# A change to a kernel

A Trainium2 kernel in raw Bass. Each change is traced through the code before it is run; then its result is given, and at the end why.

## The inputs

From the reference program:

~~~python
kernel_name = 'mk_gnn_ffn_d1_gnn_r32_88c1e4'
~~~

The reference program's inputs, by name, type and shape:

~~~text
x: float32 [3125, 256]
src: int32 [53125]
dst: int32 [53125]
L0_gnn_weight: float32 [256, 256]
L0_gnn_bias: float32 [256]
L0_ffn_U_i: float32 [256, 256]
L0_ffn_V_i: float32 [256, 256]
L0_ffn_b_i: float32 [256]
L0_ffn_U_f: float32 [256, 256]
L0_ffn_V_f: float32 [256, 256]
L0_ffn_b_f: float32 [256]
L0_ffn_U_c: float32 [256, 256]
L0_ffn_V_c: float32 [256, 256]
L0_ffn_b_c: float32 [256]
L0_ffn_U_o: float32 [256, 256]
L0_ffn_V_o: float32 [256, 256]
L0_ffn_b_o: float32 [256]
~~~

## The kernel

This version passes the check below. Parts that the changes do not touch are left out, as marked.

~~~python
from contextlib import ExitStack
import concourse.bass as bass
from concourse import mybir
F32 = mybir.dt.float32
I32 = mybir.dt.int32
U32 = mybir.dt.uint32
F16 = mybir.dt.float16
ALU = mybir.AluOpType
ACT = mybir.ActivationFunctionType
AX_X = mybir.AxisListType.X
P = 128
EPS = 1e-5
# ... lines 13 to 18 left out
HIDDEN = 24
# ... lines 20 to 23 left out
def kernel_body(nc, x, src, dst, dst_src, w_gnn, b_gnn, U_i, V_i, b_i, U_c, V_c, b_c, U_o, V_o, b_o, out):
# ... lines 25 to 65 left out
    with ExitStack() as ctx:
# ... lines 67 to 95 left out
        before = early(EDGE_ROWS, -(-ROW_PARTS * NW // 2), F16)[:, 0:ROW_PARTS * NW].rearrange("p (q w) -> p q w", q=ROW_PARTS)
# ... lines 97 to 117 left out
        LATE_KEYS = (3, 5)
# ... lines 119 to 146 left out
        iota = sb("iota", [P, P, 2], F16)
# ... lines 148 to 192 left out
        bank = [ps(f"bank{i}", [P, 512]) for i in range(8)]
        ps_count = [bank[2], bank[3], bank[4]]
        ps_sum = [bank[0], bank[1]]
        EARLY_SUMS = 8
        def sum_bank(turn):
            return bank[7] if turn == 0 else ps_sum[turn % 2]
        ps_zT = bank[5]
        ps_early = bank[7]
        ps_g = [bank[0], bank[1]]
        ps_x = [bank[2], bank[3]]
        ps_out = [bank[4], bank[6], bank[7]]
        ps_one = bank[5]
# ... lines 205 to 217 left out
        def edges_at(a, b):
            slot = a if b == 0 else 2 * ((b - 1) % 2) + a
            return bank[7][:, slot * P:(slot + 1) * P]
# ... lines 221 to 271 left out
        zT_hi = sem("zT_hi")
        zT_ready = sem("zT_ready")
        line_ps = sem("line_ps")
# ... lines 275 to 374 left out
        FIRST_LATER = (12, 11, 8)
        FIRST_GATES, FIRST_GATES_STEP, FIRST_TURN_LATER = 99, 4, 3
        LAST_AT = {FINISH_AT: (561, 580, 605, 630), NORM_AT: (575, 587, 622, 632), TURN_AT: (576, 588, 625, 635),
                   HIGH_AT: (577, 588, 625, 637), LOW_AT: (579, 589, 626, 634)}
        PLACES_END = 650
        def block_at(w, place):
            last = LAST_AT[place]
            if w in last:
                return BLOCKS - len(last) + last.index(w)
            if place != FINISH_AT:
                for b, later in enumerate(FIRST_LATER):
                    if w == b * BLOCKS + place + later:
                        return b
            b, rest = divmod(w - place, BLOCKS)
            first = 0 if place == FINISH_AT else len(FIRST_LATER)
            return b if rest == 0 and first <= b < BLOCKS - len(last) else None
        ROUND = 3.0 * 2.0 ** 22
        PAIRS = 11
        BATCHES = [(TB * b, TB * b + TB) for b in range(PAIRS)] + [(b, b + 1) for b in range(TB * PAIRS, BLOCKS)]
        UNITS = MT // 2
        def batch_of(b):
            return (b // TB, b % TB) if b < TB * PAIRS else (b - PAIRS * (TB - 1), 0)
        def out_group(w):
            g, i = divmod(w, WINDOWS)
            return (g * OUTS + i // HOT_WINDOWS, i % HOT_WINDOWS,
                    i % HOT_WINDOWS == HOT_WINDOWS - 1 or i == WINDOWS - 1)
        LAST_GATES = {PAIRS - 1: (580, 582, 584), PAIRS: (593, 595, 597), PAIRS + 1: (629, 630, 631),
                      PAIRS + 2: (640, 641, 642)}
        LAST_GATES_OUT = {PAIRS - 1: (581, 583, 585), PAIRS: (595, 596, 599), PAIRS + 1: (630, 631, 632),
                          PAIRS + 2: (639, 641, PLACES_END)}
        def gates_at(w, out=False):
            last = LAST_GATES_OUT if out else LAST_GATES
            def place(b, j1, u):
                if b in last:
                    return last[b][u]
                at = FIRST_GATES + FIRST_GATES_STEP * u if b == 0 else (j1 - 1) * BLOCKS + GATES_AT + GATES_STEP * u
                return at + (1 if out else 0)
            return [(b, (j0, j1), u) for b, (j0, j1) in enumerate(BATCHES) for u in range(UNITS)
                    if w == place(b, j1, u)]
        E_SEED, E_PRODUCTS, E_GATE, E_OUT, E_OUT_GATE, E_TANH, E_CELL, E_STATE = 1, 7, 8, 13, 14, 17, 18, 25
        E_LOW = 26
        LATE = 20
        LATE_O = bank[3]
        def late_parts(seed, products, gate, cell, state, **other):
            places = {E_SEED: seed, E_PRODUCTS: products, E_GATE: gate, E_CELL: cell, E_OUT: products,
                      E_OUT_GATE: gate, E_TANH: cell + 1, E_STATE: state, E_LOW: state + 1}
            return places | ({E_OUT: other["out"], E_OUT_GATE: other["out_gate"], E_TANH: other["tanh"]} if other else {})
        LATE_PARTS = {20: late_parts(571, 577, 578, 581, 585),
                      21: late_parts(586, 592, 593, 594, 596),
                      22: late_parts(594, 597, 599, 599, 601),
                      23: late_parts(601, 607, 608, 608, 612),
                      24: late_parts(633, 633, 636, 636, 641, out=636, out_gate=638, tanh=640)}
        LOW_PRODUCTS = 634
        BITS_LATE = 520
        BITS_FULL = 638
        def early_turn(w, part):
            for t in range(1, HIDDEN + 1):
                if t >= LATE:
                    at = LATE_PARTS[t][part]
                else:
                    at = (t + 3) * BLOCKS + 5 + part
                    if t == LATE - 1 and part == E_STATE:
                        at -= 4
                    if t == 1 and part < E_STATE:
                        at += FIRST_TURN_LATER
                if w == at:
                    return t
            return 0
        def early_cols(t):
            n = CHUNKS - 1 if ends_round(t) else CHUNKS
            return slice(0, n), slice(CHUNKS - n, CHUNKS)
        def z_by_pool(j):
            return j >= 11 and j % 2 == 1 or j >= 20
        def zs_pool(j):
            return sum(z_by_pool(u) for u in range(j + 1))
        def low_by_dve(t):
            return t >= CATCH_UP - 3
        def lows_dve(t):
            return sum(low_by_dve(u) for u in range(t + 1))
        def lows_act(t):
# ... lines 455 to 461 stand in the diff
        assert len(HOTS_OF) == BLOCKS and sum(HOTS_OF) == OUTS
        def first_hots(j):
            return range(sum(HOTS_OF[:max(0, min(j, BLOCKS))]), sum(HOTS_OF[:max(0, min(j + 1, BLOCKS))]))
        CATCH_UP = 20
        LINES_END = BLOCKS + 2
        def lines_at(j):
            if j < CATCH_UP:
                return range(max(0, j - 2), max(0, j - 1))
            return range(j - 2 if j == CATCH_UP else j - 1, min(j, BLOCKS))
        def first_counts(j):
            return first_hots(j - HOTS_LATER)
        def windows_of(k):
            g, i = divmod(k, OUTS)
            return g * WINDOWS + min(HOT_WINDOWS * i, WINDOWS)
        def early_bank(t, m0):
            return LATE_O if t >= LATE and m0 > 0 else ps_early
        def gates_bank(unit):
            return bank[4] if unit >= PAIRS * UNITS and unit < len(BATCHES) * UNITS and unit % 2 == 0 else bank[6]
        def tiles_of(eng, one):
            one(0, 0)
            with eng.Fori(0, (EDGE_COLS - 3) // 2) as i:
                one(i * 2 + 1, 1)
                one(i * 2 + 2, 0)
            one(EDGE_COLS - 2, 1)
            one(EDGE_COLS - 1, 0)
        def uv_scale(n, u):
            return w_scale[:, 1 + u:2 + u] if n == 1 else w_half[:, u:u + 1]
        uv_parts = [(n, u, w, w16) for u, (w, w16) in enumerate(((U_sb, U16), (V_sb, V16))) for n in range(3)]
        def where_far(eng, general_blocks, rounds, outputs, first=None):
            eng.wait_ge(far_ready, 1)
            with eng.If(eng.value_load(far_i[0:1, 0:1], min_val=0, max_val=1) > 0):
                if first:
                    first()
                with eng.If(eng.value_load(open_i[0:1, 0:1], min_val=0, max_val=1) > 0):
                    general_blocks()
                if rounds:
                    with eng.Fori(0, CHUNKS) as r:
                        rounds(r * STEPS + POST, r + 1)
                if outputs:
                    outputs()
        block = ctx.enter_context(nc.Block())
        @block.sync
        def _(sp):
            x_steps = x.rearrange("(c t) d -> c t d", t=STEPS)
            x1_steps = x1_dram.rearrange("(c t) d -> c t d", t=STEPS)
            out_steps = out.rearrange("(c t) d -> c t d", t=STEPS)
            dst_by_rows = dst.rearrange("(r c) -> r c", c=EDGE_COLS)
            for p0, p1 in SPLIT:
                sp.dma_start(dst_rows[p0:p1, :], dst_by_rows[p0:p1, :]).then_inc(dst_rows_in, 16)
            def load_x(c):
                js = slice(c * X_CHUNK, (c + 1) * X_CHUNK)
                for p0, p1 in SPLIT:
                    sp.dma_start(x_sb[p0:p1, js, :], x_steps[p0:p1, js, :]).then_inc(x_in[c], 16)
            load_x(0)
            load_x(1)
            sp.wait_ge(rows_known, 1)
            load_x(2)
            sp.wait_ge(win_edges_in[0], 16)
            for c in range(3, BLOCKS // X_CHUNK):
                load_x(c)
            for in_ in win_edges_in:
                sp.wait_ge(in_, 16)
            for n, (U, V, b) in enumerate(((U_i, V_i, b_i), (U_c, V_c, b_c), (U_o, V_o, b_o))):
                sp.dma_start(U_sb[:, :, n, :], U.rearrange("(a p) h -> p a h", p=P)).then_inc(weights_in, 16)
                sp.dma_start(V_sb[:, :, n, :], V.rearrange("(a p) h -> p a h", p=P)).then_inc(weights_in, 16)
                with nc.allow_non_contiguous_dma("bias columns"):
                    sp.dma_start(gb[:, n, :], b.rearrange("(a p) -> p a", p=P)).then_inc(weights_in, 16)
            sp.wait_ge(later_set, LATER)
            sp.wait_ge(line_low_act, lows_act(BLOCKS - 1))
            sp.wait_ge(line_low_dve, lows_dve(BLOCKS - 1))
            sp.dma_start(h_dram.rearrange("(j p) f -> p j f", p=NB), line).then_inc(line_stored, 16)
            def store_x1(g):
                ts = slice(RUN * ORDER_S[g], RUN * (ORDER_S[g] + 1))
                sp.dma_start(x1_steps[:, ts, :], x_sb[:, ts, :]).then_inc(x1_stored, 16)
            for g in range(GROUPS_S):
                sp.wait_ge(x1_ready, RUN * (g + 1))
                store_x1(g)
            def store_out(t0, t1, done):
                for p0, p1 in SPLIT:
                    sp.dma_start(out_steps[p0:p1, t0:t1, :], x_sb[p0:p1, t0:t1, :]).then_inc(done, 16)
# ... lines 542 to 565 left out
        def _(pool):
            later = list(range(FIRST_GROUP, GROUPS_S))
            n_later = len(later)
            nc.gpsimd.iota(row_thr[:, 0:n_later * CHUNKS], pattern=[[RUN, n_later], [STEPS, CHUNKS]],
                           base=RUN * FIRST_GROUP, channel_multiplier=0,
                           allow_small_or_imprecise_dtypes=True).then_inc(iotas, 1)
            nc.gpsimd.iota(row_thr[:, n_later * CHUNKS:NW], pattern=[[RUN, GROUPS_S - n_later], [STEPS, CHUNKS]],
                           base=0, channel_multiplier=0, allow_small_or_imprecise_dtypes=True).then_inc(iotas, 1)
            nc.gpsimd.iota(col_thr[:, 0:n_later], pattern=[[RUN, n_later]], base=RUN * FIRST_GROUP,
                           channel_multiplier=STEPS, allow_small_or_imprecise_dtypes=True).then_inc(iotas, 1)
            nc.gpsimd.iota(col_thr[:, n_later:GROUPS_S], pattern=[[RUN, GROUPS_S - n_later]], base=0,
# ... lines 577 to 584 left out
            nc.gpsimd.iota(iota[:, :, :], pattern=[[1, P], [0, 2]], base=0, channel_multiplier=0,
# ... lines 586 to 605 left out
            for b in range(WIN_BATCHES):
                pool.wait_ge(starts_known, 1 + [b < b1 for b0, b1 in KEY_ROUNDS].index(True))
                to = win_edges[:, b, :, :] if b < LATE_KEYS[0] else late_win[:, b - LATE_KEYS[0], :, :]
                pool.indirect_dma_start(
                    to.rearrange("p e a -> p (e a)"), None, dst_src,
# ... lines 611 to 643 left out
            def early_old_part(t):
                if t == 1:
                    pool.wait_ge(e_start, 2)
                elif t >= SHARP:
# ... lines 648 to 719 left out
        def _(act):
            act.dma_start(w_sb[:, 0:DH * D].rearrange("p (d h) -> p d h", d=DH),
                          w_gnn.rearrange("(a p) h -> p a h", p=P)).then_inc(w_in, 16)
            with nc.allow_non_contiguous_dma("bias to every partition"):
# ... lines 724 to 735 left out
            def copy_keys(n):
                act.wait_ge(edges_ps, n + 1)
                for b in range(*KEY_ROUNDS[n]):
                    slot = 0 if b == 0 else 2 * ((b - 1) % 2)
                    nc.scalar.activation(
                        kp[:, b * OUTS:(b + 1) * OUTS, :, :].rearrange("p k a g -> p a k g"),
                        bank[7][:, slot * P:(slot + 2) * P].rearrange("p (a k g) -> p a k g", a=2, g=HOT_WINDOWS),
                        ACT.Copy).then_inc(keys_ready, 1)
            def line_high(t):
                act.wait_ge(line_ps, t + 1)
                nc.scalar.activation(line[:, t, D:2 * D], bank[t % 2][0:NB, 0:D], ACT.Copy).then_inc(line_hi, 1)
            def line_low(t):
                act.wait_ge(line_left, lows_act(t))
                nc.scalar.activation(line[:, t, 0:D], bank[t % 2][0:NB, 0:D], ACT.Copy).then_inc(line_low_act, 1)
# ... lines 750 to 776 left out
            for j in range(LINES_END):
# ... lines 778 to 785 left out
                if j < BLOCKS:
# ... lines 787 to 789 left out
                    nc.scalar.activation(zT[:, j % 3, 0, :, :],
                                         bank[5 + j % 2][:, 0:DH * NB].rearrange("p (d n) -> p d n", d=DH),
# ... lines 792 to 817 left out
            def early_seed(t, m0, m1):
# ... lines 819 to 824 left out
                elif t == LATE:
# ... lines 826 to 837 left out
            def early_tanh(t):
                of, to = early_cols(t)
# ... lines 840 to 842 left out
                nc.scalar.activation(tc_w[:, :, of], c_st[:, c_after(t), :, to], ACT.Tanh, scale=0.5).then_inc(e_tc, 1)
# ... lines 844 to 910 left out
                                     scale=gate_scale).then_inc(o_gate[q], 1)
            def cell_tanh(q, turn, c, c0, c1):
                act.wait_ge(c_ready[q], turn)
                nc.scalar.activation(tc[:, q, :, 0:c1 - c0], c_st[:, c, :, c0:c1], ACT.Tanh,
                                     scale=0.5).then_inc(tc_ready[q], 1)
            act.wait_ge(bits_set, 1)
            act.wait_ge(gx_ready, MT * len(BATCHES) - 2)
            seed_ig(0, at_gx(HIDDEN + 1))
            gates_out(BLOCKS - 1, 1)
            act.wait_ge(gx_ready, MT * len(BATCHES))
            seed_o(0, at_gx(HIDDEN + 1))
            seed_ig(1, at_gx(HIDDEN + 1))
            act.wait_ge(e_gate, 2 * HIDDEN)
            seed_o(1, at_gx(HIDDEN + 1))
            for t in range(HIDDEN + 1, DONE + 1):
                n = t - HIDDEN
                def next_ig(q):
                    if t < DONE:
                        act.wait_ge(ig_gate[q], n)
                        seed_ig(q, at_gx(t + 1))
                def tanh_c(q):
                    cell_tanh(q, n, c_after(t), *cols_after(t, q))
                for q in range(2):
                    gate_ig(q, n)
                    gate_o(q, n)
                    next_ig(q)
                    if t < DONE:
                        act.wait_ge(o_gate[q], n)
                        seed_o(q, at_gx(t + 1))
                    tanh_c(q)
            def general_block(j):
                act.wait_ge(z2T_ps, BLOCKS + j + 1)
                nc.scalar.activation(z2T[:, 0, 0, :, 0, :],
                                     ps_zT[:, 0:DH * NB].rearrange("p (d n) -> p d n", d=DH),
                                     ACT.Copy).then_inc(z2T_hi, 1)
                for u in range(UNITS):
                    gates_out(ORDER.index(j), 1)
            def general_blocks():
                for j in range(BLOCKS):
                    general_block(j)
                act.wait_ge(gx_ready, MT * (len(BATCHES) + BLOCKS))
                act.wait_ge(bits_set, 2)
            def run_round(done, starts):
                def seed(q, s, turn):
                    act.wait_ge(ig_gate[q], turn - 1)
                    act.sem_inc(waits_passed)
                    seed_ig(q, s)
                    act.wait_ge(o_gate[q], turn - 1)
                    act.sem_inc(waits_passed)
                    seed_o(q, s)
                def gates(q, c, turn):
                    gate_ig(q, turn)
                    gate_o(q, turn)
                    cell_tanh(q, turn, c, *COLS[q])
                first = STEPS - RUN * FIRST_GROUP
                for q in range(2):
                    seed(q, first, done + 1)
                gates(0, 1, done + 1)
                for i in range(1, RUN * FIRST_GROUP):
                    turn = done + (1 + i)
                    seed(0, first + i, turn)
                    gates(1, i % RUN, turn - 1)
                    seed(1, first + i, turn)
                    gates(0, (i + 1) % RUN, turn)
                with act.Fori(FIRST_GROUP, GROUPS_S) as s:
                    for r in range(RUN):
                        turn = s * RUN + (done + (1 + r))
                        seed(0, s * RUN + (r - RUN * FIRST_GROUP), turn)
                        gates(1, r, s * RUN + (done + r))
                        seed(1, s * RUN + (r - RUN * FIRST_GROUP), turn)
                        gates(0, (r + 1) % RUN, turn)
                gates(1, 0, done + STEPS)
            where_far(act, general_blocks, run_round, None)
        @block.tensor
        def _(pe):
            pe.wait_ge(col_set, 1)
            for k in range(ROW_PARTS):
                pe.wait_ge(before_ready, k + 1)
                for b in range(WIN_BATCHES):
                    mm = nc.tensor.matmul(bank[7][0:WIN_ROWS, b:b + 1], before[:, k, b * WIN_ROWS:(b + 1) * WIN_ROWS],
# ... lines 991 to 999 stand in the diff
                for n in range(n0, n1):
                    mm = nc.tensor.transpose(to[0:1, (n - n0) * P:(n - n0 + 1) * P], w_max[:, n:n + 1], ident[:, :])
                mm.then_inc(w_max_turned, 1)
            def spread_tops(n0, n1, to, times):
                pe.wait_ge(w_max_one, times)
                nc.tensor.matmul(to[:, 2 * P:2 * P + n1 - n0], ones_row[:, :], w_one[:, n0:n1], start=True, stop=True
                                 ).then_inc(w_max_all, 1)
            pe.wait_ge(consts, CONSTS)
            pe.wait_ge(hot_pads, 1)
            turn_tops(0, 1, bank[4], 1)
            keep_busy(WARM_TOPS)
            spread_tops(0, 1, bank[4], 1)
            keep_busy(WARM_FIRST)
            def turn_keys(n):
                b0, b1 = KEY_ROUNDS[n]
                pe.wait_ge(edges_placed, n + 1)
                if n:
                    pe.wait_ge(keys_ready, b0)
                if KEY_ROUNDS[n] == LATE_KEYS:
                    pe.wait_ge(late_pads, 1)
                for b in range(b0, b1):
                    for a in (PART, KEY):
                        mm = nc.tensor.transpose(edges_at(a, b), edge_columns(a, b), ident[:, :])
                mm.then_inc(edges_ps, 1)
            def count(w):
                group, pos, _ = out_group(w)
                if pos == 0:
                    pe.wait_ge(hot_ready, group + 1)
                if pos == 0 and group >= 3:
                    pe.wait_ge(counted, group - 2)
                ring, g = group % RING, pos
                nc.tensor.matmul(ps_count[group % 3][:, pos * KEYS:(pos + 1) * KEYS],
                                 hots[:, ring, 0, g // 2, :, g % 2], hots[:, ring, 1, g // 2, 0:KEYS, g % 2],
                                 start=True, stop=True).then_inc(count_ps, 1)
            def sums(turn, s):
                of = counts[turn // RUN % 2][:, turn % RUN, s, :]
                nc.tensor.matmul(sum_bank(turn)[:, 0:D + 1], of, line[:, s, D:2 * D + 1],
                                 start=(s == 0), stop=False, skip_group_check=True)
                return nc.tensor.matmul(sum_bank(turn)[:, 0:D], of, line[:, s, 0:D],
                                        start=False, stop=(s == BLOCKS - 1), skip_group_check=True)
            for j in range(LINES_END):
                if j < BLOCKS:
                    if z_by_pool(j):
                        pe.wait_ge(z_pool, zs_pool(j))
                    else:
                        pe.wait_ge(z_ready, j + 1 - zs_pool(j))
                    if j >= 2:
                        pe.wait_ge(zT_ready, j - 1)
                    for d in range(DH):
                        mm = nc.tensor.transpose(bank[5 + j % 2][:, d * NB:(d + 1) * NB],
                                                 z[:, j % 4, d * P:(d + 1) * P], ident[0:NB, 0:NB])
                    mm.then_inc(zT_ps, 1)
                for k in first_counts(j):
                    for w in range(windows_of(k), windows_of(k + 1)):
                        count(w)
                for t in lines_at(j):
                    pe.wait_ge(zT_ready, t + 1)
                    if t == 0:
                        pe.wait_ge(later_set, 4)
                        pe.wait_ge(w_split, 1)
                        pe.wait_ge(b_split, 1)
                    if t >= 2 and low_by_dve(t - 2):
                        pe.wait_ge(line_low_dve, lows_dve(t - 2))
                    elif t >= 2:
                        pe.wait_ge(line_low_act, lows_act(t - 2))
                    nc.tensor.matmul(bank[t % 2][0:NB, 0:D], ones16[:, :], b16[:, :], start=True, stop=False)
                    parts = [(d, w_part, z_part) for w_part, z_part in PRODUCTS for d in range(DH)]
                    for n, (d, w_part, z_part) in enumerate(parts):
                        mm = nc.tensor.matmul(bank[t % 2][0:NB, 0:D], zT[:, t % 3, z_part, d, :],
                                              W16[:, w_part, d, :], start=False, stop=(n == len(parts) - 1))
                    mm.then_inc(line_ps, 1)
                for t in lines_at(j - 1):
                    if not low_by_dve(t):
                        pe.wait_ge(line_hi, t + 1)
                        nc.tensor.matmul(bank[t % 2][0:NB, 0:D], minus_one[:, :], line[:, t, D:2 * D], start=False,
                                         stop=True, skip_group_check=True).then_inc(line_left, 1)
                if j in TURN_KEYS:
# ... lines 1077 to 1082 stand in the diff
                    pe.wait_ge(later_set, LATER)
                    pe.wait_ge(line_low_act, lows_act(EARLY_SUMS - 1))
                    pe.wait_ge(line_low_dve, lows_dve(EARLY_SUMS - 1))
                    for s in range(EARLY_SUMS):
                        sums(0, s)
            def turn_z2(t):
                pe.wait_ge(z2_ready, t + 1)
                if t >= 1:
                    pe.wait_ge(z2T_ready, t)
                for d in range(DH):
                    mm = nc.tensor.transpose(ps_zT[:, d * NB:(d + 1) * NB], z2[:, t % 2, d * P:(d + 1) * P],
                                             ident[0:NB, 0:NB])
                mm.then_inc(z2T_ps, 1)
            tile = 0
            def gates_x(n_blocks, buf, turned):
                nonlocal tile
                pe.wait_ge(z2T_hi, turned)
                if tile == 0:
                    pe.wait_ge(uv_split, 3)
                at_unit = tile // 2
                if tile >= 2:
                    pe.wait_ge(gx_ready, tile - (2 if gates_bank(at_unit) is not gates_bank(at_unit - 1) else 0))
                if at_unit == PAIRS * UNITS + 1:
                    pe.wait_ge(counted, GROUPS_S * OUTS)
                at_bank = gates_bank(at_unit)
                for n, (w_part, z_part) in enumerate(PRODUCTS):
                    if z_part == 1:
                        pe.wait_ge(z2T_ready, turned)
                    for half in range(2):
                        m = (tile + half) % MT
                        for d in range(DH):
                            mm = nc.tensor.matmul(at_bank[:, half * TB * NB:half * TB * NB + n_blocks * NB],
                                                  U16[:, w_part, d, m * P:(m + 1) * P],
                                                  z2T[:, buf, z_part, d, 0:n_blocks, :].rearrange("p s k -> p (s k)"),
                                                  start=(n + half + d == 0), stop=(n == len(PRODUCTS) - 1 and d == DH - 1),
                                                  skip_group_check=True)
                tile += 2
                mm.then_inc(gx_ps, 1)
            def early_products(t, m0, m1):
                pe.wait_ge(e_seed, 2 * t - (1 if m0 == 0 else 0))
                if m0 == 0:
                    if t == 1:
                        pe.wait_ge(e_start, 2)
                    else:
                        pe.wait_ge(e_hi, t - 1)
                if t == SHARP:
                    pe.wait_ge(uv_split, 6)
                whole_ig = t == FULL and m0 == 0
                parts = PRODUCTS[:1] if t < SHARP else PRODUCTS[:2] if t < FULL or whole_ig else PRODUCTS
                for v_part, h_part in parts:
                    mm = early_product(early_bank(t, m0), m0, m1, v_part, h_part)
                if not whole_ig:
                    mm.then_inc(e_ps, 1)
            def early_product(to, m0, m1, v_part, h_part):
                for m in range(m0, m1):
                    for d in range(HH):
                        mm = nc.tensor.matmul(to[:, (m - m0) * CHUNKS:(m - m0 + 1) * CHUNKS],
                                              V16[:, v_part, d, m * P:(m + 1) * P], h16[:, h_part, d, :], start=False,
                                              stop=(d == HH - 1), skip_group_check=True)
                return mm
            def early_low():
                pe.wait_ge(e_lo, 1)
                early_product(ps_early, 0, 2 * HH, *PRODUCTS[2]).then_inc(e_ps, 1)
            def set_bits(have=()):
                for q, (c0, c1) in enumerate(COLS):
                    for to, m in ((ps_g[q], 2 * HH), (ps_x[q], HH)):
                        if any(to is b for b in have):
                            continue
                        mm = nc.tensor.matmul(to[:, 0:m * (c1 - c0)], V16[:, 0, 0, 0:P],
                                              V16[:, 0, 0, 0:m * (c1 - c0)], start=True, stop=True)
                mm.then_inc(bits_set, 1)
            for w in range(PLACES_END):
                if w + WINDOWS < NW:
                    count(w + WINDOWS)
                if w == 26:
                    turn_tops(1, 3, ps_zT, 2)
                if w == 45:
                    spread_tops(1, 3, ps_zT, 2)
                if w == TURN_LATE_KEYS:
                    turn_keys(len(TURN_KEYS))
# ... lines 1163 to 1205 left out
            def multiply(q, m0, m1, to, part, last):
# ... lines 1207 to 1209 left out
                for m in range(m0, m1):
                    for d in range(HH):
                        mm = nc.tensor.matmul(
                            to[:, m % (2 * HH) * n:(m % (2 * HH) + 1) * n], V16[:, v_part, d, m * P:(m + 1) * P],
# ... lines 1214 to 1300 left out
        def _(dve):
# ... lines 1302 to 1316 left out
            def floor_of(to, t, n):
                link(nc.vector.tensor_scalar(to, t, 1.0 / n, -(n - 1) / (2.0 * n), ALU.mult, ALU.add))
                rounded(to)
# ... lines 1320 to 1424 left out
            def one_hots(k):
# ... lines 1426 to 1431 left out
                nc.vector.tensor_tensor(hots[:, k % RING, :, :, 0:KEYS, :].rearrange("p a h n g -> p (a h) n g"),
                                        iota[:, 0:KEYS, :].unsqueeze(1).to_broadcast(of),
                                        pairs.unsqueeze(2).to_broadcast(of), ALU.is_equal).then_inc(hot_ready, 1)
            rows_ps = bank[7][0:WIN_ROWS, 0:WIN_BATCHES]
# ... lines 1436 to 1443 left out
            top(0, 1, bank[4], 1)
            chunk_stats(2, 3)
            scales(0, 1, 6, bank[4], 1)
# ... lines 1447 to 1452 left out
            def zT_low(t):
                dve.wait_ge(zT_hi, t + 1)
                nc.vector.tensor_tensor(zT[:, t % 3, 1, :, :],
                                        bank[5 + t % 2][:, 0:DH * NB].rearrange("p (d n) -> p d n", d=DH),
                                        zT[:, t % 3, 0, :, :], ALU.subtract).then_inc(zT_ready, 1)
            def line_low(t):
                dve.wait_ge(line_hi, t + 1)
                nc.vector.tensor_tensor(line[:, t, 0:D], bank[t % 2][0:NB, 0:D], line[:, t, D:2 * D],
# ... lines 1461 to 1545 left out
            def count_covered():
                def key_test(to, value, op):
                    link(nc.vector.tensor_scalar(to.rearrange("p (k g) -> p k g", g=HOT_WINDOWS), kp[:, :, KEY, :],
# ... lines 1549 to 1560 left out
            def early_cell(t):
# ... lines 1562 to 1567 left out
                of, to = early_cols(t)
                nc.vector.scalar_tensor_tensor(out=c_st[:, c_after(t), :, to], in0=hc_w[:, :, of], scalar=0.5,
                                               in1=ig_w[:, :, of], op0=ALU.mult, op1=ALU.add).then_inc(e_c, 1)
            def early_state(t):
                dve.wait_ge(e_tc, t)
                of, to = early_cols(t)
                state = nc.vector.scalar_tensor_tensor(out=h16[:, 0, :, to], in0=gate_w[:, 2 * HH:MT, of], scalar=1.0,
# ... lines 1575 to 1582 left out
            def early_exact(t):
                if t == HIDDEN:
                    dve.wait_ge(line_stored, 16)
                to = h_after(t) if t == HIDDEN else h_start[:, :, :]
                nc.vector.scalar_tensor_tensor(out=to, in0=gate_w[:, 2 * HH:MT, :], scalar=1.0, in1=tc_w,
# ... lines 1588 to 1592 left out
                nc.vector.tensor_tensor(h16[:, 1, :, :], to, h16[:, 0, :, :], ALU.subtract).then_inc(e_lo, 1)
# ... lines 1594 to 1639 left out
            def state(q, to, n):
                return nc.vector.scalar_tensor_tensor(out=to, in0=gate[:, q, 2 * HH:MT, 0:n], scalar=1.0,
# ... lines 1642 to 1708 left out
            for t in range(HIDDEN + 1, DONE + 1):
# ... lines 1710 to 1714 left out
                for q in range(2):
# ... lines 1716 to 1718 left out
                    elif q == 1 and t < DONE:
# ... lines 1720 to 1744 left out
            def general_block(j):
                link(nc.vector.tensor_scalar(g_rel, g_key, -float(j * P), None, ALU.add))
                def one(e, b):
# ... lines 1748 to 1751 left out
                    nc.vector.tensor_scalar(g_hot[:, b, :], iota[0:EDGE_ROWS, :, 0], g_rel[:, bass.ds(e, 1)], None,
# ... lines 1753 to 1838 left out
~~~

## The check

Each version is built for the chip and then run in the instruction-level simulator with its race detector on. The run must end, and the outputs must be finite and agree with the reference within bounds. A version can fail by a data race, a semaphore race, a deadlock, NaN or inf, wrong values, a read of memory that it has not written, or a refusal by the build. The simulator fills memory that was never written with NaN and refuses most reads of bytes that still belong to an earlier tile.

## Change 1, to the kernel above

~~~diff
--- before.py
+++ after.py
@@ -455,7 +455,7 @@
             return t + 1 - lows_dve(t)
         PLACE_KEYS, TURN_KEYS = (4, 12), (5, 14)
         HOTS_FROM, HOTS_LATER = 6, 3
-        WARM_TOPS, WARM_FIRST, WARM_EACH = 8, 21, 1
+        WARM_TOPS, WARM_FIRST, WARM_EACH, WARM_END = 8, 21, 1, 15
         HOTS_AHEAD = 3
         FIRST_HOTS = OUTS + HOTS_AHEAD
         HOTS_OF = [0] * HOTS_FROM + [2, 1, 1, 1, 2, 2, 1] + [2] * 11 + [0]
@@ -991,9 +991,9 @@
                                           ones_col[0:EDGE_ROWS, 0:1], start=(k + b == 0), stop=(k == ROW_PARTS - 1),
                                           skip_group_check=True)
             mm.then_inc(before_ps, 1)
-            def keep_busy(n):
+            def keep_busy(n, to=bank[3][:, 0:2 * P]):
                 for _ in range(n):
-                    nc.tensor.matmul(bank[3][:, 0:2 * P], iota[:, :, 0], iota[:, :, :].rearrange("p n g -> p (n g)"),
+                    nc.tensor.matmul(to, iota[:, :, 0], iota[:, :, :].rearrange("p n g -> p (n g)"),
                                      start=True, stop=True)
             def turn_tops(n0, n1, to, times):
                 pe.wait_ge(w_max_ready, times)
@@ -1077,6 +1077,8 @@
                     turn_keys(TURN_KEYS.index(j))
                 if j < HOTS_FROM + HOTS_LATER:
                     keep_busy(WARM_EACH)
+                elif j < WARM_END:
+                    keep_busy(WARM_EACH, bank[5 + j % 2][:, 2 * P:4 * P])
                 if j == LINES_END - 1:
                     pe.wait_ge(counted, OUTS)
                     pe.wait_ge(keys_ready, KEY_ROUNDS[len(TURN_KEYS) - 1][1])
~~~

### Trace

1. The diff, hunk by hunk.
 - Constants: `WARM_END = 15` is added beside `WARM_EACH = 1`.
 - `keep_busy(n, to=bank[3][:, 0:2 * P])`: the destination becomes a parameter, and the default is the old destination.
 - In the `for j in range(LINES_END)` loop of the tensor queue: for `j` from HOTS_FROM + HOTS_LATER = 9 to 14, one matmul goes to `bank[5 + j % 2][:, 2 * P:4 * P]`, columns 256 to 511 of banks 6 (odd j) and 5 (even j), all 128 partitions, with `start=True, stop=True`. No semaphore is added.

2. Operand legality. `iota[:, :, 0]` is [128,128] F16 with a step of two, and the moving operand is 256 columns of F16; both are unchanged. The output is 256 fp32 columns, bytes 1024 to 2047 of one 2 KiB bank. The default argument is evaluated at the `def`, after `bank` exists. iota is written by Pool, and the earlier `keep_busy(WARM_TOPS)` follows `pe.wait_ge(consts, CONSTS)` on the same queue, so the source was already being read.

3. What lives in banks 5 and 6 at that time? `nc.tensor.transpose(bank[5 + j % 2][:, d * NB:(d + 1) * NB], z[...], ident[0:NB, 0:NB])` writes DH*NB columns on 128 partitions. DH and NB have left-out definitions. `bank[5 + j % 2][:, 0:DH * NB]` is read by ACT (the zT high copy) and by DVE (`zT_low`). Bytes are disjoint if DH*NB <= 256; in `gates_x` the half offset TB*NB with DH chunks gives no direct bound, but an overlap would have to be weighed with the order.

4. Trip j = 9. PE waits for z and `zT_ready >= 8`, meaning zT_low of t = 7 is finished, so bank 6 is free. It transposes into bank 6 (5 + 9 % 2 = 6), and `mm.then_inc(zT_ps, 1)` lets ACT read bank 6. Next come the counts, then `lines_at(9)` = range(7, 8), t = 7: `pe.wait_ge(zT_ready, 8)`, already met. Then `lines_at(8)` = range(6, 7): `line_hi >= 7` if ACT does that low part. Then `keep_busy(1, bank[6][:, 256:512])`.

5. Is anything between the transposes of j = 9 and this matmul waiting for ACT's and DVE's reads of block 9? Those reads signal zT_hi and then zT_ready = 10. The greatest zT_ready wait issued on PE by the end of trip 9 is 8. The line_hi wait is for t = 6, which comes from line_ps 7, long before block 9's copy. Hence nothing in the printed lines holds the matmul until the copy is done.

6. ACT reads `bank[5 + j % 2][:, 0:DH * NB]` after zT_ps reaches j + 1, on the very bank the new matmul writes. The Trainium skill's PSUM page states that a TensorE write and a ScalarE or VectorE access to one bank and 32-partition quadrant at the same time is a PSUM_COLLISION, disjoint columns included. Both accesses span all partitions. So column separation does not close this.

7. Could ACT order be transitive through another wait? For j = 9, `first_counts(9)` is `first_hots(6)` with HOTS_OF[6] = 2, k = 0, 1; `count` waits `hot_ready >= group + 1`. That is a DVE increment in `one_hots`. If DVE issued `one_hots` after zT_low(9), the wait would carry the order; that DVE loop is left out. But the transposes' z wait comes before the transposes themselves; HOTS_AHEAD = 3 makes DVE write hots ahead, not behind. `turn_keys` occurs at j = 14 only (`TURN_KEYS = (5, 14)`), waiting `edges_placed >= 2` and `keys_ready >= b0`, neither for block 14's reads.

8. Trip j = 12: transposes go to bank 5, with zT_ready >= 11, so block 10's reads there are over. `lines_at(12)` is t = 10, waiting zT_ready >= 11; line lows concern banks 0 and 1. Then the matmul writes bank 5 while ACT's copy of block 12 may be running. Trip 14, the last, repeats it on bank 5. Trip 15 has no extra matmul, since 15 < 15 is false.

9. Correctness of values: would `start=True` clear bits that matter? Transposes accumulate nothing, and the next transpose of that bank is two trips later. Apart from the collision of step 6, values are safe if the columns are disjoint. With `ps_zT = bank[5]` later, `turn_tops` rewrites before reading. Bank 6 later starts each gates group with start.

10. Deadlock: the added matmuls wait for nothing and increment nothing, so counts hold.

11. Weighing: the unordered PE write against the ACT and DVE reads of the same bank, in six trips, is the finding. The old destination, bank 3, was untouched by others before trip 9; the new one is the bank just handed to ACT. The forecast is a data race in the form of a PSUM bank conflict. The remaining doubt is whether the detector counts disjoint columns, or a left-out DVE order.

Verdict before the run: it fails with a data race (chance of passing: 14 in 100).

### Result

The version failed with a data race.

~~~text
PsumBankConflict: PSUM bank conflict (core 0): PE WRITE(bank6) and the earlier Activation READ(bank6) both use PSUM bank 6, partitions 0-31, and nothing orders them: the earlier instruction is Activation instruction #43 and engine PE is only synchronized with Activation instructions through #41.
Prior Instruction I-3332 : ACT Activation wait:S[line_ps]>=7 out=[dt.float16@gx_set+2048:[[38500, 128], [1, 250]]] in=[dt.float32@bank6_set:[[512, 128], [1, 250]], 0, 1, 0] func=ActivationFunctionType.Copy  update:S[zT_hi]++1
Current Instruction I-6143 :  PE Matmult out=[dt.float32@bank6_set+256:[[512, 128], [1, 256]]] in=[dt.float16@iota_set:[[256, 128], [1, 256]], dt.float16@iota_set:[[256, 128], [2, 128]]] start_tensor_calc=True stop_tensor_calc=True tile_size=(128, 128) tile_position=(0, 0) 
~~~

## Trying a fix

Steps 4 to 6 found it. I-6143 is the filler at column 256 of bank 6, and I-3332 the 250-column copy signalling zT_hi, likely block 9's. PE knows Activation through #41, not #43. The filler needs the other bank, after `zT_ready` reaches j; even trips repeat the fault.

~~~diff
--- before.py
+++ after.py
@@ -1079,5 +1079,6 @@
                     keep_busy(WARM_EACH)
                 elif j < WARM_END:
-                    keep_busy(WARM_EACH, bank[5 + j % 2][:, 2 * P:4 * P])
+                    pe.wait_ge(zT_ready, j)
+                    keep_busy(WARM_EACH, bank[5 + (j + 1) % 2][:, 2 * P:4 * P])
                 if j == LINES_END - 1:
                     pe.wait_ge(counted, OUTS)
~~~

Trip j now writes the bank of block j - 1, whose ACT and DVE reads are over once `zT_ready` reaches j. Trip j + 1 makes that very wait before its transposes into this bank, and PE signals nothing in between, so no deadlock is added. Those transposes follow the filler in queue order, before any new reader. The small doubt left is a reader of bank 5 or 6 in left-out lines. Chance of passing: 94 in 100.

The patched version passed the check.

The run confirms the cure: every added matmul in trips 9 to 14 now follows the reads of the block before, and no deadlock appeared; it was not run on a chip. The order added is only a wait that the next trip makes anyway. Given up is the filler's overlap with those reads. That the filler "needs the other bank" is too strong: by the same rule it could keep its bank if it stood after the trip's own `zT_ready` wait and before the transposes.

## Why change 1 failed

The deciding rule, from the Trainium skill's page on PSUM and enforced by the check, is that two engines must not use one bank and quadrant together, even at disjoint columns.

Before change 1, the transposes had their `zT_ready` wait for the bank's last block, and the warm-up wrote only bank 3, before the loop and in trips 0 to 8.

A chip would be exposed too: the page reports an error and wrong reads.

The trace in hindsight. The deciding steps are 5 and 6. Two slips. Step 5 puts the source of the `line_hi` wait "long before block 9's copy", but the message shows a copy that itself waits for `line_ps>=7`, which fits block 9: slot `j % 3` = 0 was last used by line 6. Only "long" is wrong: that wait's source does come before the copy, since PE had passed the wait and was synchronized only through #41, so the step's conclusion stands. Step 7 says turn_keys "occurs at j = 14 only", but `TURN_KEYS = (5, 14)` also gives trip 5; 14 is the only one among trips 9 to 14. Its point on `HOTS_AHEAD` rested on a left-out DVE loop, and the lag that the printed `first_counts` gives is `HOTS_LATER = 3`; the message settles that nothing ordered this first pair. Step 3's open width is settled as 250 columns, below the offset of 256. Step 11's doubt about disjoint columns is settled: the checker goes by bank and partitions, not by columns. The message names only an ACT read; the DVE reads and the later trips follow from the code, and the patched version orders them all.

To carry over. When a filler matmul is moved to a PSUM bank that is handed to another engine, check by bank and quadrant, not by columns, that a wait covers the other engine's last access and that the filler comes before the next handover.
